# A change to a kernel

A Trainium2 kernel in raw Bass. Each change is traced through the code before it is run; then its result is given, and at the end why.

## The inputs

From the reference program:

~~~python
kernel_name = 'mk_macaron_d1_jaxref_r8_05fe4f'
~~~

The reference program's inputs, by name, type and shape:

~~~text
L0_attn_x: float32 [8, 512, 128]
L0_attn_Wq: float32 [128, 128]
L0_attn_Wk: float32 [128, 64]
L0_attn_Wv: float32 [128, 64]
L0_attn_Wo: float32 [128, 128]
L0_attn_head_scales: float32 [8]
L0_attn_head_dirs: float32 [8, 3]
L0_ffn_gate_w: float32 [16, 128]
L0_ffn_w1: float32 [16, 128, 512]
L0_ffn_w2: float32 [16, 512, 128]
~~~

## The kernel

This version passes the check below. Parts that the changes do not touch are left out, as marked.

~~~python
from contextlib import ExitStack
import numpy as np
import concourse.bass as bass
from concourse import mybir
F32 = mybir.dt.float32
BF16 = mybir.dt.bfloat16
I32 = mybir.dt.int32
ALU = mybir.AluOpType
ACT = mybir.ActivationFunctionType
X = mybir.AxisListType.X
P = 128
B, T, D = 8, 512, 128
TOKENS = B * T
TILES = TOKENS // P
TB = T // P
H, KV, HD = 8, 4, 16
G = H // KV
SINKS = 4
E, FF = 16, 512
CAP = 320
# ... lines 21 to 29 left out
MASKED = -1e30
PAYS = 4
RG = P // KV
HEADS = H + KV
SINK_FROM = 2
ST = TB - SINK_FROM
def constants():
# ... lines 37 to 39 left out
    def add(name, a):
        a = np.ascontiguousarray(a, np.float32).reshape(P, -1)
        tabs[name] = a
        cols[name] = a.shape[1]
# ... lines 44 to 55 left out
    own_kv = (row // RG == np.arange(KV)[None, :]) & (row % RG < SINKS)
# ... lines 57 to 66 left out
    own = np.where(p[None, :] <= q[:, None], 0.0, MASKED)
# ... lines 68 to 84 left out
class Count:
# ... lines 86 to 92 left out
    def value(self):
        at = self.base + self.local
        return at if self.turn is None else self.turn * self.per + at
# ... lines 96 to 98 left out
class Bank:
    def __init__(self):
        self.last = None
    def take(self, eng, i, sem, reads, wait=lambda eng, s, value: eng.wait_ge(s, value)):
        if self.last is not None:
            s, value, at = self.last
            v = value(at if isinstance(at, int) == isinstance(i, int) else i - 1)
            if not isinstance(v, int) or v > 0:
                wait(eng, s, v)
        self.last = (sem, reads, i)
    def drain(self, eng, i):
        s, value, at = self.last
        eng.wait_ge(s, value(at if isinstance(at, int) else i - 1))
def macaron(nc, x, Wq, Wk, Wv, Wo, head_scales, head_dirs, gate_w, w1, w2, out):
# ... lines 113 to 126 left out
    with ctx:
        def sb(name, shape, dt=F32):
            return ctx.enter_context(nc.sbuf_tensor(name, shape, dt))
        def sem(name):
            return ctx.enter_context(nc.semaphore(name))
        cft = sb("cft", [P, cf.shape[1]])
        cht = sb("cht", [P, ch.shape[1]], BF16)
        tab = {k: cft[:, a:b] for k, (a, b) in at.items()}
# ... lines 135 to 150 left out
        stats = sb("stats", [P, TB, 6])
        mv_b = sb("mv", [P, B, TB, 2])
        veps_b = sb("veps", [P, B, TB])
        rstd_b = sb("rstd", [P, B, TB])
        mv, veps, rstd = ([a[:, b] for b in range(B)] for a in (mv_b, veps_b, rstd_b))
        nbias = sb("nbias", [P, TB])
        xn = sb("xn", [P, TB, D])
# ... lines 158 to 160 left out
        lexp = sb("lexp", [P, TB, E])
        lsum = sb("lsum", [P, TB])
        cand = sb("cand", [P, TB, E])
        first = sb("first", [P, TB])
# ... lines 165 to 168 left out
        limit = sb("limit", [P, TB])
# ... lines 170 to 181 left out
        astats = sb("astats", [P, TB, 6])
        amv = sb("amv", [P, TB, 2])
        aveps = sb("aveps", [P, TB])
# ... lines 185 to 205 left out
        vsink = [sb(f"vsink{i}", [P, P]) for i in range(2)]
        probs = [sb(f"probs{i}", [P, KV, 2, G, P]) for i in range(2)]
        ou = sb("ou", [P, G, P])
        rden = sb("rden", [P, G, KV])
        on = sb("on", [P, D])
        oT = sb("oT", [P, P])
        sc = [ctx.enter_context(nc.psum_tensor(f"sc{i}", [P, 2, 512], F32)) for i in range(2)]
        b4, b5, b6, b7 = (ctx.enter_context(nc.psum_tensor(f"b{i}", [P, 512], F32)) for i in (4, 5, 6, 7))
        hid = [sc[0][:, 0, 0:CAP], sc[0][:, 1, 0:CAP], sc[1][:, 0, 0:CAP], sc[1][:, 1, 0:CAP]]
        yps = [b6[:, 0:CAP], b7[:, 0:CAP]]
        b7s = b7[:, 2 * D:2 * D + H * SINKS]
        tables_in = sem("tables_in")
        weights_in = sem("weights_in")
        fresh_made = sem("fresh_made")
        fresh_out = [sem("fresh_out0"), sem("fresh_out1")]
        x_in = [sem("x_in0"), sem("x_in1")]
        x_copied = sem("x_copied")
        x1_in = sem("x1_in")
        rows_in = sem("rows_in")
# ... lines 225 to 232 left out
        r_var = sem("r_var")
        r_rstd = sem("r_rstd")
        r_shift = sem("r_shift")
        r_xn = sem("r_xn")
        r_turned = sem("r_turned")
        r_xnT = sem("r_xnT")
        r_logits = sem("r_logits")
        r_diff = sem("r_diff")
# ... lines 241 to 246 left out
        scattered = [sem(f"scattered{i}") for i in range(PAYS)]
# ... lines 248 to 257 left out
        a_var = sem("a_var")
        a_rstd = sem("a_rstd")
        a_shift = sem("a_shift")
        a_xn = sem("a_xn")
# ... lines 262 to 268 left out
        a_vs = sem("a_vs")
        a_vsink = sem("a_vsink")
# ... lines 271 to 275 left out
        sink_ready = sem("sink_ready")
        nm_ready = sem("nm_ready")
# ... lines 278 to 283 left out
        st_exp = sem("st_exp")
# ... lines 285 to 291 left out
        x_added = sem("x_added")
        N_WEIGHTS = 8
        def wait(eng, s, value):
            if not isinstance(value, int) or value > 0:
                eng.wait_ge(s, value)
        def wait_apart(eng, s, value):
            if isinstance(value, int):
                return wait(eng, s, value)
            value = eng.to_reg(value)
            eng.wait_ge(tables_in, 48)
            eng.wait_ge(s, value)
        def has(i, n):
            return not isinstance(i, int) or 0 <= i < n
        def sweep(eng, step, start, lo, hi, stop, counts=()):
# ... lines 306 to 315 left out
        def sweep2(eng, step, start, lo, hi, stop, counts=()):
# ... lines 317 to 329 left out
        HALVES = (range(0, TB // 2), range(TB // 2, TB))
        LAST = 2 * B - 1
        def scattered_of(b):
            return scattered[b % PAYS], 16 * TB * ((B + b) // PAYS)
# ... lines 334 to 343 left out
        def sink_tile(b, t):
            return b * ST + t - SINK_FROM
        block = ctx.enter_context(nc.Block())
        @block.sync
        def _(sp):
# ... lines 349 to 408 left out
            for b in range(B):
                wait(sp, x1_in, 16 * b)
                sp.dma_start(xall[:, TB * b:TB * (b + 1), :], x1_b[b]).then_inc(x1_in, 16)
            for a in range(PAIRS):
                sp.dma_start(slots_p[1][a], fresh[:]).then_inc(fresh_out[1], 16)
            for b in range(B):
                sp.wait_ge(x_added, TB * (b + 1))
# ... lines 416 to 420 left out
        def _(pe):
            mm, turn = nc.tensor.matmul, nc.tensor.transpose
            bank4, bank5, bank6, bank7 = Bank(), Bank(), Bank(), Bank()
            def warm(n, into=sc[1][:, 1, :]):
                for _ in range(n):
                    mm(into, identb, cht[:, 0:512], start=True, stop=True)
# ... lines 427 to 441 stand in the diff
            def r_ranks(g, i, g_of, bank, ps, ts=range(TB)):
                n = len(ts)
                pe.wait_ge(r_onehot, g + 1)
                if bank is not None:
                    bank.take(pe, i, r_based, lambda i: g_of(i) + 1)
                mm(ps[:, 0:n * E], tab16["upto"], onehot[:, ts[0]:ts[0] + n].rearrange("p t e -> p (t e)"), start=True, stop=False, skip_group_check=True)
                for t in range(n):
                    last = mm(ps[:, E * (t + 1):E * (n + 1)].rearrange("p (t e) -> p t e", e=E), tab16["ones"],
                              onehot[:, ts[0] + t:ts[0] + t + 1, :].to_broadcast([P, n - t, E]), start=False, stop=(t == n - 1), skip_group_check=True)
                last.then_inc(r_rank, 1)
            def route_step(k):
                if has(k + 1, B):
                    r_turn(k + 1, k, lambda i: i + 1, bank4, b4, (k + 1) * TB)
                if has(k, B):
                    r_ranks(k, k, lambda i: i, bank7, b7)
                if has(k + 1, B):
                    r_logit(k + 1, k, lambda i: i + 1, bank5, b5)
            for k in range(-1, B):
                route_step(k)
            def experts(phase):
                g0 = PAIRS * phase
                def turn_in(p):
                    g = p + g0
                    wait(pe, e_rows, (max(g - 2, g0) if isinstance(p, int) else g - 2) * PC)
                    for c in range(PC):
                        pe.wait_ge(e_xn, g * PC + (c + 1))
                        last = turn(b4[:, P * c:P * (c + 1)] if c < 4 else b5[:, 0:P], en[:, c, :], ident)
# ... lines 469 to 530 left out
            def a_turn(bb, b):
                bank6.take(pe, b, a_xnT, lambda b: b + 4)
                for t in range(TB):
                    pe.wait_ge(a_xn, bb * TB + (t + 1))
                    last = turn(b6[:, P * t:P * (t + 1)], an[:, t, :], ident)
                last.then_inc(a_turned, 1)
# ... lines 537 to 555 left out
            def masks(n, t, h, maxed):
# ... lines 557 to 559 left out
                for jj in range(2):
                    bank = sc[h][:, jj, :].rearrange("p (b g q) -> p b g q", b=2, g=G)
                    mm(bank[:, lo:], identb, table[:, lo:].unsqueeze(2).to_broadcast([P, 2 - lo, G, P]),
                       start=True, stop=False, skip_group_check=True)
            def score(t, j, g):
                lo = 0 if t else P
                rows_j = slice(RG * j, RG * (j + 1))
                bank = sc[j // 2][:, j % 2, :].rearrange("p (g k) -> p g k", g=G)
# ... lines 568 to 570 left out
            def turned_score(t, j, kb):
                rows_j = slice(RG * j, RG * (j + 1))
                bank = sc[j // 2][:, j % 2, :].rearrange("p (b g q) -> p b g q", b=2, g=G)
                return mm(bank[:, kb], qkT[rows_j, t - 1 + kb, G * P:], qnT[t % 2][rows_j], start=False, stop=(kb == 1), skip_group_check=True)
            def both_scores(c, tc, k, t, h):
# ... lines 576 to 579 left out
                if fresh_half:
# ... lines 581 to 583 left out
                    wait(pe, st_exp, c * 2 - 3 + h)
                for i in range(2):
                    for jj in range(2):
                        if fresh_half:
                            last_s = score(tc, 2 * h + jj, i)
                            if i and jj:
                                last_s.then_inc(s_ready, 1)
                    for jj in range(2):
                        if old_half and (i or t):
# ... lines 593 to 601 stand in the diff
                last.then_inc(sink_ready, 1)
            def turned_sinks(k, t, b):
# ... lines 604 to 611 stand in the diff
            def values(n, t):
                pe.wait_ge(v_copied, n + 1)
                wait(pe, u_copied, n)
                wait(pe, o_normed, n)
                pe.wait_ge(st_exp, n * 2 + 2)
                first = 0 if t else 1
                for kb in range(first, 2):
                    for j in range(KV):
                        last = mm(b5[2 * HD * j:2 * HD * (j + 1), 0:G * P], vaug[:, t - 1 + kb, j, :],
                                  probs[t % 2][:, j, kb].rearrange("p g q -> p (g q)"),
                                  start=(kb == first), stop=(t < SINK_FROM and kb == 1), skip_group_check=True)
                if t < SINK_FROM:
                    last.then_inc(pv_ready, 1)
            def sink_product(t, bb):
                pe.wait_ge(ps_exp, sink_tile(bb, t) + 1)
                pe.wait_ge(a_vsink, bb + 1)
                mm(b5[:, 0:G * P], vsink[bb % 2][:, :], psT[t % 2][:, :], start=False, stop=True, skip_group_check=True).then_inc(pv_ready, 1)
# ... lines 629 to 633 left out
            def turn_out(n, b, d, t=0):
                pe.wait_ge(o_normed, n + 1)
                if t >= SINK_FROM:
                    pe.wait_ge(o_copied, n)
                else:
                    bank4.take(pe, b, o_copied, lambda b: b * TB + d + 1)
                turn(b4[:, 3 * P:4 * P], on[:, :], ident).then_inc(o_turned, 1)
            def project(n, b, d):
                pe.wait_ge(o_copied, n + 1)
                bank7.take(pe, b, x_added, lambda b: b * TB + d + 1)
                mm(b7[:, 0:D], oT[:, :], wo[:, :], start=True, stop=True).then_inc(wo_ready, 1)
# ... lines 645 to 651 stand in the diff
                    if has(k, TILES):
                        turn_qn(k, t, b)
                    if has(f, TILES):
# ... lines 655 to 666 stand in the diff
                    if has(f, TILES):
# ... lines 668 to 694 stand in the diff
                bank_t, bank_l, bank_r = Bank(), Bank(), Bank()
                r_ranks(full, B, lambda i: full, bank_r, ranks)
                turn_out(TILES - 2, B, -2)
                r_turn(late[0], B, lambda i: late[0], bank_t, turned, LAST * TB, HALVES[0])
                project(TILES - 2, B, -2)
                turn_sums(TILES - 1)
                r_logit(late[0], B, lambda i: late[0], bank_l, logits, HALVES[0])
                turn_out(TILES - 1, B, -1)
                project(TILES - 1, B, -1)
                r_ranks(late[0], B, lambda i: late[0], bank_r, ranks, HALVES[0])
                warm(6, b5[:, :])
                r_turn(late[1], B, lambda i: late[1], bank_t, turned, LAST * TB, HALVES[1])
                warm(2, b5[:, :])
                r_logit(late[1], B, lambda i: late[1], bank_l, logits, HALVES[1])
                r_ranks(late[1], B, lambda i: late[1], bank_r, ranks, HALVES[1])
            for b in range(-3, B):
                step(b)
            closing()
            pe.wait_ge(st_exp, 2 * TILES)
            pe.wait_ge(u_copied, TILES)
            bank4.drain(pe, 0)
            bank6.drain(pe, 0)
            bank7.drain(pe, 0)
            experts(1)
        @block.scalar
        def _(act):
            act.wait_ge(gw_turned, 1)
            nc.scalar.copy(gwT[:, :], b6[:, 0:E]).then_inc(gw_copied, 1)
            def normalise(n0, dst, r, nb, done, which=range(TB)):
                for t in which:
                    nc.scalar.activation(dst[:, t, :], tiles(n0 + t, 1).rearrange("p a d -> p (a d)"), ACT.Identity,
                                         scale=r[:, t:t + 1], bias=nb[:, t:t + 1]).then_inc(done, 1)
            def r_norm_wait(g):
                wait_apart(act, r_turned, min(g, LAST))
                wait_apart(act, r_shift, g + 1)
            def r_copy(g, ps=b4, ts=range(TB)):
                act.wait_ge(r_turned, g + 1)
                wait(act, r_logits, min(g, LAST))
                nc.scalar.copy(xnT[:, ts[0]:ts[-1] + 1].rearrange("p t c -> p (t c)"), ps[:, P * ts[0]:P * (ts[-1] + 1)]).then_inc(r_xnT, 1)
            def r_exps(g, ts=range(TB)):
                act.wait_ge(r_diff, g + 1)
                some = slice(ts[0], ts[-1] + 1)
                nc.scalar.activation(lexp[:, some].rearrange("p t e -> p (t e)"), ldiff[:, some].rearrange("p t e -> p (t e)"), ACT.Exp).then_inc(r_exp, 1)
            def r_pay(b, ts=range(TB)):
                act.wait_ge(*scattered_of(b))
                nc.scalar.copy(pay[b % PAYS][:, ts[0]:ts[-1] + 1, 0:D], tiles(b * TB + ts[0], len(ts))).then_inc(r_payx, 1)
            def route_step(k):
# ... lines 742 to 745 left out
                if has(k, B):
                    r_exps(k)
                    act.wait_ge(x_in[k % 2], 16 * (k // 2 + 1))
                    wait(act, scattered[k % PAYS], 16 * TB * (k // PAYS))
# ... lines 750 to 781 left out
            def qkv_copy(bb, half):
                act.wait_ge(a_qkv, bb * 2 + half + 1)
                wait(act, a_roped, bb * 2)
                ps = b6[:, :].rearrange("p (u h d) -> p u h d", u=2, d=HD)
                nc.scalar.copy(qkv[:, 2 * half:2 * half + 2], ps[:, :, 0:H + KV])
                nc.scalar.copy(vall[:, bass.ds(bb * TB + 2 * half, 2)].rearrange("p u k d -> p u (k d)"),
                               b6[:, :].rearrange("p (u c) -> p u c", u=2)[:, :, D + KV * HD:]).then_inc(a_qkv_copied, 1)
            def sums_copy(f):
                act.wait_ge(pv_ready, f + 1)
                wait(act, u_turned, f)
                nc.scalar.copy(ou[:].rearrange("p g q -> p (g q)"), b5[:, 0:G * P]).then_inc(u_copied, 1)
            def out_copy(f):
                act.wait_ge(o_turned, f + 1)
                wait(act, wo_ready, f)
                nc.scalar.copy(oT[:, :], b4[:, 3 * P:4 * P]).then_inc(o_copied, 1)
            def qk_copy(d, td):
                act.wait_ge(qk_turned, d + 1)
                nc.scalar.copy(qkT[:, td, :], b4[:, 0:3 * P]).then_inc(qk_copied, 1)
            def qn_copy(k, t):
                act.wait_ge(qn_turned, k + 1)
                nc.scalar.copy(qnT[t % 2][:].rearrange("p g q -> p (g q)"), b6[:, 0:G * P]).then_inc(qn_copied, 1)
            def exps(k, t, h):
                act.wait_ge(st_ready, k * 2 + h + 1)
                wait(act, pv_ready, k - 1)
                if t:
                    nc.scalar.activation(probs[t % 2][:, 2 * h:2 * h + 2].rearrange("p j b g q -> p j (b g q)"),
                                         sc[h][:], ACT.Exp).then_inc(st_exp, 1)
                else:
                    nc.scalar.activation(probs[0][:, 2 * h:2 * h + 2, 1].rearrange("p j g q -> p j (g q)"),
                                         sc[h][:, :, G * P:2 * G * P], ACT.Exp).then_inc(st_exp, 1)
            def sink_exps(k, t, b):
                act.wait_ge(ps_ready, sink_tile(b, t) + 1)
                wait(act, pv_ready, k - 1)
                nc.scalar.activation(psT[t % 2][:, :], b4[:, 0:G * P], ACT.Exp).then_inc(ps_exp, 1)
            def anT_copy(bb):
                act.wait_ge(a_turned, bb + 1)
                wait(act, a_qkv, bb * 2)
                nc.scalar.copy(anT[:].rearrange("p t c -> p (t c)"), b6[:, :]).then_inc(a_xnT, 1)
            def step(b):
                for t in range(TB):
                    k = b * TB + t
                    d, e, f = k + 2, k - 1, k - 2
                    td, te = (t + 2) % TB, (t - 1) % TB
# ... lines 825 to 831 stand in the diff
                        qn_copy(k, t)
                    if has(d, TILES):
                        qk_copy(d, td)
                    if t == 1 and has(b + 3, B) and b > -2:
                        a_norm_wait(b + 3)
                        normalise((b + 3) * TB, an, arstd, anbias, a_xn, (0, 1))
                    if t == 3 and has(b - 1, B):
                        r_norm_wait(b - 1 + B)
# ... lines 840 to 845 stand in the diff
                        sink_exps(k, t, b)
                    if t == 2 and has(b + 3, B):
                        anT_copy(b + 3)
                    if t < 2 and has(b + 2, B):
                        qkv_copy(b + 2, t)
                    if t == 1 and has(b + 3, B):
                        if b <= -2:
# ... lines 853 to 867 stand in the diff
                r_norm_wait(LAST)
                normalise((B - 1) * TB, xn, rstd[1], nbias, r_xn, HALVES[0])
                out_copy(TILES - 2)
                r_copy(LAST, turned, HALVES[0])
                sums_copy(TILES - 1)
                out_copy(TILES - 1)
                r_exps(LAST, HALVES[0])
                r_pay(B - 1, HALVES[0])
                r_norm_wait(LAST + 1)
                normalise((B - 1) * TB, xn, rstd[1], nbias, r_xn, HALVES[1])
                r_copy(LAST + 1, turned, HALVES[1])
                r_exps(LAST + 1, HALVES[1])
                r_pay(B - 1, HALVES[1])
# ... lines 881 to 885 left out
        def _(dve):
            v = nc.vector
            chain = Count(vec_chain)
            def link(ins, wait=wait):
                ins.then_inc(vec_chain, 1)
                wait(dve, vec_chain, chain.up())
            def mark(ins):
                ins.then_inc(vec_chain, 1)
                return chain.up()
            def need(value):
                wait(dve, vec_chain, value)
# ... lines 897 to 911 stand in the diff
            def r_shift_of(g, s, ts=range(TB)):
                dve.wait_ge(r_rstd, g + 1)
                wait(dve, r_xn, min(g, LAST) * TB)
                shift(mv[s], rstd[s], nbias, r_shift, ts)
            def r_route(g, s, n, before, ps, ts=range(TB)):
                n_ts, some = len(ts), slice(ts[0], ts[-1] + 1)
                logits = ps[:, ts[0] * E:(ts[-1] + 1) * E].rearrange("p (t e) -> p t e", e=E)
                dve.wait_ge(r_logits, g + 1)
                largest = mark(v.tensor_reduce(lmax[:, some], logits, X, ALU.max))
                need(largest)
                v.tensor_tensor(ldiff[:, some], logits, lmax[:, some].unsqueeze(2).to_broadcast([P, n_ts, E]), ALU.subtract).then_inc(r_diff, 1)
                dve.wait_ge(r_diff, g + 1)
                candidates = mark(v.scalar_tensor_tensor(cand[:, some], ldiff[:, some], 0.0, tab["descend"].unsqueeze(1).to_broadcast([P, n_ts, E]), ALU.is_equal, ALU.mult))
                need(candidates)
                chosen = mark(v.tensor_reduce(first[:, some], cand[:, some], X, ALU.max))
                need(chosen)
                v.tensor_tensor(onehot[:, some], cand[:, some], first[:, some].unsqueeze(2).to_broadcast([P, n_ts, E]), ALU.is_equal).then_inc(r_onehot, 1)
                wait(dve, scattered[s], before)
                v.tensor_copy(pay[s][:, some, MEAN], mv[n][:, some, 0])
                v.tensor_copy(pay[s][:, some, RSTD], rstd[n][:, some])
                v.tensor_copy(pay[s][:, some, TOKEN], tok_now[:, some])
                v.tensor_scalar(tok_now[:, some], tok_now[:, some], float(T), None, ALU.add)
            def r_places(g, ps=b7, ts=range(TB)):
                n_ts, some = len(ts), slice(ts[0], ts[-1] + 1)
                dve.wait_ge(r_rank, g + 1)
# ... lines 937 to 949 stand in the diff
                link(v.tensor_tensor(valid[:, some], slot[:, some], limit[:, some], ALU.is_lt))
                v.reciprocal(pay[s][:, some, WEIGHT], lsum[:, some])
                link(v.scalar_tensor_tensor(slot[:, some], slot[:, some], NOWHERE, valid[:, some], ALU.subtract, ALU.mult))
# ... lines 953 to 959 stand in the diff
            r_means(0)
            dve.wait_ge(tables_in, 48)
            fresh_ranks()
            r_shift_of(0, 0)
            r_means(1)
            r_means(2)
            r_shift_of(1, 1)
# ... lines 967 to 978 left out
            def experts(phase):
                g0 = PAIRS * phase
                def norm(p):
# ... lines 982 to 984 left out
                    for c in range(PC):
                        r = rows[:, bass.ds(p, 1), c, :].rearrange("p a w -> p (a w)")
                        v.tensor_scalar(en[:, c, :], r[:, 0:D], r[:, MEAN:MEAN + 1], r[:, RSTD:RSTD + 1], ALU.subtract, ALU.mult).then_inc(e_xn, 1)
                def copy_in(p):
# ... lines 989 to 992 left out
                    v.tensor_copy(enT[:, 4, :], b5[:, 0:P]).then_inc(e_xT, 1)
# ... lines 994 to 1015 left out
            def maxima(n, t, h):
# ... lines 1017 to 1021 left out
                for i in range(H // 2):
                    jj, g = i // G, i % G
                    head = KV * g + 2 * h + jj
                    ins = v.tensor_tensor_reduce(junk[:, head, lo:], sc[h][:, jj, 2 * P * g + lo:2 * P * (g + 1)], table[:, lo:],
# ... lines 1026 to 1037 left out
            def sink_keys(b):
                dve.wait_ge(qk_copied, b * TB + 1)
                wait(dve, sink_ready, b * ST)
# ... lines 1041 to 1043 left out
                v.tensor_tensor(ksink[:, :].rearrange("p (j s) -> p j s", s=SINKS), k0,
                                tab["sink_rows"].rearrange("p (j s) -> p j s", s=SINKS), ALU.mult).then_inc(a_ksink, 1)
            def bend(bb):
                dve.wait_ge(a_roped, bb * 2 + 2)
                q3 = qk[bb % 3][:, :, 0:H, 0:3]
                d4 = dirs[:].unsqueeze(1).to_broadcast([P, TB, H, 3])
                link(v.tensor_tensor(dprod[:], q3, d4, ALU.mult))
                link(v.tensor_reduce(dsum[:], dprod[:], X, ALU.add))
                link(v.tensor_tensor(dscaled[:], dsum[:], hs4[:].rearrange("p g j -> p (g j)").unsqueeze(1).to_broadcast([P, TB, H]), ALU.mult))
                link(v.tensor_tensor(dprod[:], dscaled[:].unsqueeze(3).to_broadcast([P, TB, H, 3]), d4, ALU.mult))
                v.tensor_tensor(q3, q3, dprod[:], ALU.add).then_inc(a_bent, 1)
            def add(n):
                dve.wait_ge(wo_ready, n + 1)
                xf = tiles(n, 1).rearrange("p a d -> p (a d)")
                v.tensor_tensor(xf, b7[:, 0:D], xf, ALU.add).then_inc(x_added, 1)
            def output(n):
                dve.wait_ge(u_turned, n + 1)
                o5 = b5[:, G * P:2 * G * P].rearrange("p (g j u d) -> p g j u d", g=G, u=2, d=HD)
                link(v.reciprocal(rden[:], o5[:, :, :, 1, 0]))
                wait(dve, o_turned, n)
                v.tensor_tensor(on[:, :].rearrange("p (j g d) -> p g j d", g=G, d=HD), o5[:, :, :, 0],
                                rden[:].unsqueeze(3).to_broadcast([P, G, KV, HD]), ALU.mult).then_inc(o_normed, 1)
            def r_means_half(h):
                dve.wait_ge(x_added, (B - 1) * TB + HALVES[h][-1] + 1)
                dve.wait_ge(r_xn, LAST * TB)
                means((B - 1) * TB, stats, mv[1], veps[1], r_var, HALVES[h])
            def a_means(bb):
                dve.wait_ge(x1_in, (bb + 1) * 16)
                wait(dve, a_xn, bb * TB)
                means(bb * TB, astats, amv, aveps, a_var)
            def sink_rows_of(b):
                dve.wait_ge(a_vs, b + 1)
                wait(dve, pv_ready, (b - 1) * TB)
                v.tensor_tensor(vsink[b % 2][:, :], b7[:, 0:P], tab["own_kv"], ALU.mult).then_inc(a_vsink, 1)
# ... lines 1078 to 1084 stand in the diff
                        shift(amv, arstd, anbias, a_shift)
                    if has(c, TILES):
                        maxima(c, tc, 0)
                    if t == 3 and b == -2:
                        dve.wait_ge(a_qkv_copied, 2)
                        rotate(v, link, 1, 0)
# ... lines 1091 to 1119 stand in the diff
                logits, ranks = sc[0][:, 0, :], sc[0][:, 1, :]
# ... lines 1121 to 1126 stand in the diff
                r_route(LAST, (B - 1) % PAYS, 1, scattered_of(B - 1)[1], logits, ts=HALVES[0])
                add(TILES - 1)
                r_means_half(1)
                r_place(LAST, (B - 1) % PAYS, ranks, HALVES[0])
                r_shift_of(LAST + 1, 1, HALVES[1])
                r_route(LAST + 1, (B - 1) % PAYS, 1, scattered_of(B - 1)[1], logits, ts=HALVES[1])
                r_place(LAST + 1, (B - 1) % PAYS, ranks, HALVES[1])
            a_means(0)
            for b in range(-3, B):
                step(b)
            closing()
            experts(1)
        @block.gpsimd
        def _(pool):
            gp = nc.gpsimd
            chain = Count(pool_chain)
            def link(ins):
                ins.then_inc(pool_chain, 1)
                pool.wait_ge(pool_chain, chain.up())
# ... lines 1146 to 1153 left out
            def rstds(g, ve, r, var, done):
                pool.wait_ge(var, g + 1)
                gp.tensor_tensor(r[:, :], ve[:, :], nhalf[:, 0], ALU.pow).then_inc(done, 1)
            def rstds_of_two(g):
                pool.wait_ge(r_var, g + 2)
                gp.tensor_tensor(rstd_b[:, g:g + 2], veps_b[:, g:g + 2], nhalf[:], ALU.pow).then_inc(r_rstd, 2)
            def scatter(g, s, phase, which=range(TB)):
                wait_apart(pool, r_slots, g + 1)
                wait_apart(pool, r_payx, g + 1)
                for t in which:
                    gp.indirect_dma_start(out=slots_d[phase], out_offset=bass.IndirectOffsetOnAxis(ap=slot_i[s][:, t:t + 1], axis=0),
                                          in_=pay[s][:, t, :], in_offset=None, bounds_check=E * CAP - 1, oob_is_err=False).then_inc(scattered[s], 16)
# ... lines 1166 to 1215 left out
            def rstds_of_half(h):
                ts = HALVES[h]
# ... lines 1218 to 1249 left out
~~~

## The check

Each version is built for the chip and then run in the instruction-level simulator with its race detector on. The run must end, and the outputs must be finite and agree with the reference within bounds. A version can fail by a data race, a semaphore race, a deadlock, NaN or inf, wrong values, a read of memory that it has not written, or a refusal by the build. The simulator fills memory that was never written with NaN and refuses most reads of bytes that still belong to an earlier tile.

## Change 1, to the kernel above

~~~diff
--- before.py
+++ after.py
@@ -427,15 +427,17 @@
             pe.wait_ge(tables_in, 48)
             bank6.take(pe, 0, gw_copied, lambda i: 1)
             turn(b6[:, 0:E], gw[:, :], ident[0:E, 0:E]).then_inc(gw_turned, 1)
+            def beside(eng, s, value):
+                pass
             def r_turn(g, i, g_of, bank, ps, normed, ts=range(TB)):
                 bank.take(pe, i, r_xnT, lambda i: g_of(i) + 1)
                 for t in ts:
                     pe.wait_ge(r_xn, normed + (t + 1))
                     last = turn(ps[:, P * t:P * (t + 1)], xn[:, t, :], ident)
                 last.then_inc(r_turned, 1)
-            def r_logit(g, i, g_of, bank, ps, ts=range(TB)):
+            def r_logit(g, i, g_of, bank, ps, ts=range(TB), free=lambda eng, s, value: eng.wait_ge(s, value)):
                 pe.wait_ge(r_xnT, g + 1)
-                bank.take(pe, i, r_diff, lambda i: g_of(i) + 1)
+                bank.take(pe, i, r_diff, lambda i: g_of(i) + 1, free)
                 for t in ts:
                     last = mm(ps[:, E * t:E * (t + 1)], xnT[:, t, :], gwT[:, :], start=(t == ts[0]), stop=(t == ts[-1]), skip_group_check=True)
                 last.then_inc(r_logits, 1)
@@ -593,9 +595,9 @@
                             last_t = turned_score(t, 2 * (1 - h) + jj, i)
                             if i and jj:
                                 last_t.then_inc(st_ready, 1)
-            def sink_scores(t, b):
+            def sink_scores(t, b, free):
                 pe.wait_ge(a_ksink, b + 1)
-                bank7.take(pe, b, nm_ready, lambda b: b * TB + t + 1)
+                bank7.take(pe, b, nm_ready, lambda b: b * TB + t + 1, free)
                 for g in range(G):
                     last = mm(b7s[:, KV * SINKS * g:KV * SINKS * (g + 1)], qkT[:, t, P * g:P * (g + 1)], ksink[:, :],
                               start=(g == 0), stop=(g == G - 1), skip_group_check=True)
@@ -604,8 +606,8 @@
                 pe.wait_ge(qn_copied, k + 1)
                 bank4.take(pe, b, ps_exp, lambda b: sink_tile(b, t) + 1)
                 mm(b4[:, 0:G * P], ksinkb[:, :, :].rearrange("p j s -> p (j s)"), qnT[t % 2][:].rearrange("p g q -> p (g q)"), start=True, stop=True).then_inc(ps_ready, 1)
-            def sink_values(b):
-                bank7.take(pe, b, a_vsink, lambda b: b + 1)
+            def sink_values(b, free):
+                bank7.take(pe, b, a_vsink, lambda b: b + 1, free)
                 pe.wait_ge(v_copied, b * TB + 1)
                 mm(b7[:, 0:P], tab["repeat"][0:SINKS, :],
                    vaug[0:SINKS, 0].rearrange("p j c -> p (j c)"), start=True, stop=True).then_inc(a_vs, 1)
@@ -645,7 +647,7 @@
             def step(b):
                 for t in range(TB):
                     k = b * TB + t
-                    c, d, e, f = k + 1, k + 2, k - 1, k - 2
+                    c, d, e, f, o = k + 1, k + 2, k - 1, k - 2, k - 3
                     tc, td, te = (t + 1) % TB, (t + 2) % TB, (t - 1) % TB
                     be, bd = b + (t - 1) // TB, b + (t + 2) // TB
                     both_scores(c, tc, k - 1, te, 0)
@@ -655,12 +657,19 @@
                         turn_sums(f)
                     if has(d, TILES):
                         turn_qk(d, td, bd, b, t + 2)
+                    free = wait
+                    if has(o, TILES):
+                        project(o, b, t - 3)
+                        free = beside
                     if t == 0 and has(b, B):
-                        sink_values(b)
-                    if has(c, TILES) and tc >= SINK_FROM:
-                        sink_scores(tc, b)
+                        sink_values(b, free)
+                        free = beside
+                    if t == 0 and has(b - 2, B):
+                        r_logit(b - 2 + B, b, lambda i: i - 2 + B, bank7, b7, free=free)
                     if t == 1 and has(b - 2, B):
                         r_ranks(b - 2 + B, b, None, None, b7)
+                    if has(c, TILES) and tc >= SINK_FROM:
+                        sink_scores(tc, b, free)
                     both_scores(c, tc, k, t, 1)
                     if has(k, TILES) and t >= SINK_FROM:
                         turned_sinks(k, t, b)
@@ -668,27 +677,24 @@
                         turn_out(f, b, t - 2, t)
                     if has(e, TILES):
                         values(e, te)
-                    if t == 2 and has(b + 3, B):
-                        a_turn(b + 3, b)
-                        if b < -1:
-                            warm(2 if b == -3 else 5)
-                    if t == 0 and has(b - 2, B):
-                        r_logit(b - 2 + B, b, lambda i: i - 2 + B, bank7, b7)
                     if t < 2 and has(b + 2, B):
                         a_project(b + 2, b, t)
                         if t == 1 and b == -2:
                             warm(5)
                     if has(e, TILES) and te >= SINK_FROM:
                         sink_product(te, be)
-                    if has(f, TILES):
-                        project(f, b, t - 2)
+                    if t == 2 and has(b + 3, B):
+                        a_turn(b + 3, b)
+                        if b < -1:
+                            warm(2 if b == -3 else 5)
                     if t == 3 and has(b - 1, B):
-                        r_turn(b - 1 + B, b, lambda i: i - 1 + B, bank4, b4, (b - 1 + B) * TB)
+                        r_turn(b - 1 + B, b, lambda i: i - 1 + B, bank6, b6, (b - 1 + B) * TB)
             def closing():
                 full, late = LAST - 1, (LAST, LAST + 1)
                 both_scores(TILES, 0, TILES - 1, TB - 1, 0)
                 r_logit(full, B, lambda i: full, bank7, b7)
                 turn_sums(TILES - 2)
+                project(TILES - 3, B, -3)
                 values(TILES - 1, TB - 1)
                 sink_product(TB - 1, B - 1)
                 turned, logits, ranks = sc[1][:, 0, :], sc[0][:, 0, :], sc[0][:, 1, :]
@@ -825,7 +831,7 @@
                     if has(f, TILES):
                         sums_copy(f)
                     if t == 0 and has(b - 2, B):
-                        r_copy(b - 2 + B)
+                        r_copy(b - 2 + B, b6)
                     if has(e, TILES):
                         exps(e, te, 1)
                     if has(k, TILES):
@@ -840,6 +846,8 @@
                         normalise((b - 1) * TB, xn, rstd[0], nbias, r_xn, (0, 1))
                     if has(k, TILES):
                         exps(k, t, 0)
+                    if t == 3 and has(b - 1, B):
+                        normalise((b - 1) * TB, xn, rstd[0], nbias, r_xn, (2, 3))
                     if has(f, TILES):
                         out_copy(f)
                     if has(k, TILES) and t >= SINK_FROM:
@@ -853,15 +861,13 @@
                             a_norm_wait(b + 3)
                             normalise((b + 3) * TB, an, arstd, anbias, a_xn, (0, 1))
                         normalise((b + 3) * TB, an, arstd, anbias, a_xn, (2, 3))
-                    if t == 3 and has(b - 1, B):
-                        normalise((b - 1) * TB, xn, rstd[0], nbias, r_xn, (2, 3))
                     if t == 0 and has(b - 2, B):
                         r_exps(b - 2 + B)
                         r_pay(b - 2)
             def closing():
                 turned = sc[1][:, 0, :]
                 sums_copy(TILES - 2)
-                r_copy(LAST - 1)
+                r_copy(LAST - 1, b6)
                 exps(TILES - 1, TB - 1, 1)
                 r_exps(LAST - 1)
                 r_pay(B - 2)
@@ -897,15 +903,20 @@
             def fresh_ranks():
                 v.tensor_copy(base[:, :], tab["base"])
                 link(v.tensor_copy(tok_now[:, :], tab["token"]))
-            def means(n0, st, m, ve, done, ts=range(TB)):
-                some = slice(ts[0], ts[-1] + 1)
+            def bn_stats(n0, st, ts):
                 for t in ts:
                     ins = v.bn_stats(st[:, t, :], tiles(n0 + t, 1).rearrange("p a d -> p (a d)"))
-                link(ins, wait_apart)
+                mark(ins)
+            def aggregate(st, m, ve, done, ts=range(TB)):
+                some = slice(ts[0], ts[-1] + 1)
+                need(chain.value())
                 for t in ts:
                     ins = v.bn_aggr(m[:, t, :], st[:, t, :])
                 link(ins)
                 v.tensor_scalar(ve[:, some], m[:, some, 1], EPS, None, ALU.add).then_inc(done, 1)
+            def means(n0, st, m, ve, done, ts=range(TB)):
+                bn_stats(n0, st, ts)
+                aggregate(st, m, ve, done, ts)
             def shift(m, r, nb, done, ts=range(TB)):
                 some = slice(ts[0], ts[-1] + 1)
                 v.scalar_tensor_tensor(nb[:, some], m[:, some, 0], -1.0, r[:, some], ALU.mult, ALU.mult).then_inc(done, 1)
@@ -937,13 +948,15 @@
                 link(v.tensor_tensor(place[:, some], ps[:, 0:n_ts * E].rearrange("p (t e) -> p t e", e=E),
                                      base[:, :].unsqueeze(1).to_broadcast([P, n_ts, E]), ALU.add))
                 v.tensor_tensor(base[:, :], ps[:, n_ts * E:(n_ts + 1) * E], base[:, :], ALU.add).then_inc(r_based, 1)
-            def r_slot(g, s, ts=range(TB)):
+            def r_own(g, ts=range(TB)):
                 some = slice(ts[0], ts[-1] + 1)
                 v.tensor_tensor(place[:, some], place[:, some], onehot[:, some], ALU.mult)
                 dve.wait_ge(r_exp, g + 1)
-                summed = mark(v.tensor_reduce(lsum[:, some], lexp[:, some], X, ALU.add))
-                v.tensor_scalar(limit[:, some], first[:, some], -float(CAP), float((E + 1) * CAP), ALU.mult, ALU.add)
-                need(summed)
+                v.tensor_reduce(lsum[:, some], lexp[:, some], X, ALU.add)
+                return mark(v.tensor_scalar(limit[:, some], first[:, some], -float(CAP), float((E + 1) * CAP), ALU.mult, ALU.add))
+            def r_slot(g, s, own, ts=range(TB)):
+                some = slice(ts[0], ts[-1] + 1)
+                need(own)
                 slotted = mark(v.tensor_reduce(slot[:, some], place[:, some], X, ALU.add))
                 doubled = mark(v.tensor_scalar(lsum[:, some], lsum[:, some], 2.0, None, ALU.mult))
                 need(slotted)
@@ -953,7 +966,7 @@
                 v.tensor_scalar(slot_i[s][:, some], slot[:, some], NOWHERE, None, ALU.add).then_inc(r_slots, 1)
             def r_place(g, s, ps=b7, ts=range(TB)):
                 r_places(g, ps, ts)
-                r_slot(g, s, ts)
+                r_slot(g, s, r_own(g, ts), ts)
             def r_means(k):
                 dve.wait_ge(x_in[k % 2], 16 * (k // 2 + 1))
                 means(k * TB, stats, mv[k], veps[k], r_var)
@@ -1078,7 +1091,7 @@
             def step(b):
                 for t in range(TB):
                     k = b * TB + t
-                    c, f = k + 1, k - 2
+                    c, f, o = k + 1, k - 2, k - 3
                     tc = (t + 1) % TB
                     if t == 0 and has(b + 3, B):
                         dve.wait_ge(a_rstd, b + 4)
@@ -1091,29 +1104,43 @@
                     if has(f, TILES):
                         output(f)
                     if t == 0 and has(b, B):
+                        dve.wait_ge(a_vs, b + 1)
+                    if t == 0 and has(b - 2, B):
+                        dve.wait_ge(r_logits, b - 2 + B + 1)
+                    if has(c, TILES) and tc >= SINK_FROM:
+                        dve.wait_ge(sink_ready, sink_tile(b, tc) + 1)
+                    if has(o, TILES):
+                        add(o)
+                    if t == 0 and has(b, B):
                         sink_rows_of(b)
                         sink_keys(b)
                     if t == 1 and has(b - 2, B):
                         r_places(b - 2 + B)
+                        owned = r_own(b - 2 + B)
                     if t == 3 and has(b - 1, B):
                         r_shift_of(b - 1 + B, 0)
-                    if t == 3 and has(b + 2, B):
-                        bend(b + 2)
                     if t == 2 and has(b - 1, B):
-                        dve.wait_ge(x_added, b * TB)
                         dve.wait_ge(r_xn, (b - 1 + B) * TB)
-                        means((b - 1) * TB, stats, mv[0], veps[0], r_var)
+                        bn_stats((b - 1) * TB, stats, (0, 1, 2))
+                    if t == 3 and has(b + 4, B):
+                        dve.wait_ge(x1_in, (b + 5) * 16)
+                        bn_stats((b + 4) * TB, astats, range(TB))
                     if has(c, TILES):
                         maxima(c, tc, 1)
                         least(c, tc, b + (t + 1) // TB)
                     if t == 1 and has(b - 2, B):
-                        r_slot(b - 2 + B, (b - 2) % PAYS)
+                        r_slot(b - 2 + B, (b - 2) % PAYS, owned)
+                    if t == 2 and has(b - 1, B):
+                        dve.wait_ge(x_added, b * TB)
+                        bn_stats((b - 1) * TB, stats, (3,))
+                        aggregate(stats, mv[0], veps[0], r_var)
                     if t == 3 and has(b + 4, B):
-                        a_means(b + 4)
+                        wait(dve, a_xn, (b + 4) * TB)
+                        aggregate(astats, amv, aveps, a_var)
+                    if t == 3 and has(b + 2, B):
+                        bend(b + 2)
                     if t == 0 and has(b - 2, B):
                         r_route(b - 2 + B, (b - 2) % PAYS, 0, scattered_of(b - 2)[1], b7)
-                    if has(f, TILES):
-                        add(f)
                 if b == B - 1:
                     r_means_half(0)
             def closing():
@@ -1121,6 +1148,7 @@
                 r_route(LAST - 1, (B - 2) % PAYS, 0, scattered_of(B - 2)[1], b7)
                 r_shift_of(LAST, 1, HALVES[0])
                 output(TILES - 2)
+                add(TILES - 3)
                 r_place(LAST - 1, (B - 2) % PAYS, ranks)
                 add(TILES - 2)
                 output(TILES - 1)
~~~

### Trace

1. The diff, in its order.
- `beside` is a wait function that does nothing. `r_logit`, `sink_scores` and `sink_values` gain a `free` argument (b7).
- PE `step`: o = k - 3. `project(o)` moves to the front of the b7 users, and `project(f)` goes. `r_logit`, `r_ranks` and `sink_scores` are reordered. `a_turn` moves later, and `r_turn` goes from b4 to b6.
- PE `closing`: `project(TILES - 3, B, -3)` is added after `turn_sums`.
- ACT: `r_copy` reads b6, and the `normalise` of (2, 3) moves earlier.
- DVE: `means` splits into `bn_stats` and `aggregate`. `r_slot` splits into `r_own` and `r_slot`.
- DVE `step`: waits on a_vs, r_logits and sink_ready come before a new `add(o)`, and `add(f)` at the end goes. `bend` and the means pieces move.
- DVE `closing`: `add(TILES - 3)` is added after `output(TILES - 2)`.

2. The b7 columns. `project` writes `b7[:, 0:D]`, columns 0 to 127. `sink_values` writes `b7[:, 0:P]`, also 0 to 127. `r_logit` writes E * TB = 64 columns, 0 to 63. `r_ranks` writes 5 * 16 = 80 columns, 0 to 79. `sink_scores` uses `b7s`, which starts at 2 * 128 = 256.

3. Does skipping the wait keep the contents apart? First trip with both: b = 1, t = 0, k = 4, o = 1. `project(1)` takes the bank after x_added >= 1 and writes 0 to 127. `free = beside`, so `sink_values(1, beside)` waits only for a_ksink-independent v_copied >= 5, then writes 0 to 127 with start=True. DVE runs `dve.wait_ge(a_vs, 2)` and then `add(1)`, which reads `b7[:, 0:D]`. It therefore gets the sink values and not the projection. The printed lines shift no columns.

4. Is that also a race? Both writes are matmuls on TensorE, and the Trainium skill's page on the PSUM buffer says matmuls start and complete in program order. The DVE read is held by a_vs, which the later matmul increments. The next take, `project(2)` at t = 1, waits a_vsink >= 2, raised by `sink_rows_of(1)` after `add(1)` on DVE. The accesses are ordered, so the effect is wrong contents.

5. A middle trip: b = 3, t = 0. `project(9)`, `sink_values(3)` and `r_logit(9)` follow each other, the last overwriting columns 0 to 63. DVE waits a_vs, r_logits >= 10, then `add(9)`, then `sink_rows_of(3)`. At t = 1 `r_ranks` follows `project(10)`; DVE waits sink_ready, raised by `sink_scores(2)` issued after `r_ranks`. The matmuls have ended before `add(10)` reads. Again ordered, with wrong contents.

6. Do these DVE waits close a cycle in the steady part? At t = 1, `sink_scores` needs a_ksink, given by `sink_keys` at t = 0, and `r_ranks` needs r_onehot, given by `r_route` at the end of t = 0. At t = 0, `r_logit` needs r_xnT from ACT `r_copy`, which needs r_turned from t = 3 of the trip before. `project(o)` needs o_copied >= o + 1, from `out_copy(f)` one step earlier. ACT `out_copy(f)` needs wo_ready >= f, which `project(f - 1)`, that is `project(o)` of the same step, meets. No cycle among these lines.

7. `bn_stats` and `aggregate`. At t = 2, tiles 0, 1, 2 of batch b - 1 have been added at the latest at t = 1 (o = 4b - 2), and `link` in `output` stands between. Tile 3 is added at t = 2 (o = 4b - 1), so `dve.wait_ge(x_added, 4b)` is met by exactly 4b adds. That count closes. `aggregate` waits on the marked chain value.

8. `r_own` marks its last instruction; `r_slot` needs that mark. In-order DVE instructions and the chain value cover `place`, `lsum` and `limit`.

9. `r_turn` on b6 uses the bank6 record, which `a_turn` at t = 2 also uses; ACT reads `b6` under r_turned. Other bank6 users (`turn_qn`, `a_project`) are partly left out, so no verdict rests there.

10. The end of the last batch. DVE `step` still ends with `if b == B - 1: r_means_half(0)`, which begins `dve.wait_ge(x_added, (B - 1) * TB + HALVES[h][-1] + 1)`. With B = 8, TB = 4, HALVES[0] = (0, 1): 28 + 1 + 1 = 30.

11. How many increments can x_added have by then? Only `add` increments it, one each, on DVE. Before the change, `add(f)` at k = 31 had f = 29, so adds 0 to 29 gave 30. Now `add(o)` at k = 31 has o = 28, so adds 0 to 28 give 29.

12. Could another line supply the thirtieth? `add(TILES - 3)` = `add(29)` stands in DVE `closing`, after `r_route(LAST - 1, ...)`, `r_shift_of(LAST, 1, HALVES[0])` and `output(TILES - 2)`. `closing()` is called after `step(7)` returns, so it is behind the wait in the same queue. The PE side agrees: `project(29)` is also in `closing`. DVE waits at 29 for 30 for ever.

13. What follows: r_var for the late half is never raised, and SP's last `sp.wait_ge(x_added, 32)` never passes. This holds on every schedule.

14. Ranking. The b7 overwrite of steps 3 to 5 would give finite wrong values, but outputs are compared only after the run ends, and it cannot end. No race was found on the printed lines. The forecast is a hang: DVE stopped on x_added >= 30 in `r_means_half(0)`.

Verdict before the run: it deadlocks (chance of passing: 2 in 100).

### Result

The version deadlocked.

~~~text
DeadlockException: Deadlock detected!
simulate(): machine quiescent with 12 timeline(s) still parked — deadlock:
  Core 0: DVE waits for an instruction of its own.
  The program has branches, so an instruction said to be still to come may never run.
  Core 0: DVE is stuck at I-6524 (EventSemaphore, just before kernel.py:908): x_added (Sem185) is 29 and must be >= 30. DVE I-6556 (TensorTensor, kernel.py:1071) would add 1, but comes 20 instructions after this wait, on the same engine; 2 more instructions would add to it.
  Core 0: PL is stuck at I-7818 (TensorTensor, kernel.py:1247): r_var (Sem120) is 15 and must be >= 16. DVE I-6531 (TensorScalarPtr, kernel.py:916) would add 1, but comes 5 instructions after I-6524, where DVE is stuck; 1 more instruction would add to it.
  Core 0: SP is stuck at I-211 (DMACopy, kernel.py:416): x_added (Sem185) is 29 and must be >= 32. DVE I-6556 (TensorTensor, kernel.py:1071) would add 1, but comes 20 instructions after I-6524, where DVE is stuck; 2 more instructions would add to it.
  Core 0: ACT is stuck at I-4257 (Activation, kernel.py:743): r_diff (Sem127) is 14 and must be >= 15. DVE I-6535 (TensorTensor, kernel.py:933) would add 1, but comes 7 ins
~~~

## Trying a fix

Steps 10 to 12 found the hang: DVE at x_added 29, needing 30. The PL, SP and ACT waits printed before the message is cut follow from it. Steps 3 to 5 found the hidden b7 overwrite; `r_logit` also overwrites the sink values. A repair needs `add(29)` first and separate columns.

~~~diff
--- before.py
+++ after.py
@@ -644,5 +644,5 @@
                 pe.wait_ge(o_copied, n + 1)
                 bank7.take(pe, b, x_added, lambda b: b * TB + d + 1)
-                mm(b7[:, 0:D], oT[:, :], wo[:, :], start=True, stop=True).then_inc(wo_ready, 1)
+                mm(b7[:, D:2 * D], oT[:, :], wo[:, :], start=True, stop=True).then_inc(wo_ready, 1)
             def step(b):
                 for t in range(TB):
@@ -666,5 +666,5 @@
                         free = beside
                     if t == 0 and has(b - 2, B):
-                        r_logit(b - 2 + B, b, lambda i: i - 2 + B, bank7, b7, free=free)
+                        r_logit(b - 2 + B, b, lambda i: i - 2 + B, bank7, b7[:, 3 * D:4 * D], free=free)
                     if t == 1 and has(b - 2, B):
                         r_ranks(b - 2 + B, b, None, None, b7)
@@ -1069,5 +1069,5 @@
                 dve.wait_ge(wo_ready, n + 1)
                 xf = tiles(n, 1).rearrange("p a d -> p (a d)")
-                v.tensor_tensor(xf, b7[:, 0:D], xf, ALU.add).then_inc(x_added, 1)
+                v.tensor_tensor(xf, b7[:, D:2 * D], xf, ALU.add).then_inc(x_added, 1)
             def output(n):
                 dve.wait_ge(u_turned, n + 1)
@@ -1141,13 +1141,12 @@
                         bend(b + 2)
                     if t == 0 and has(b - 2, B):
-                        r_route(b - 2 + B, (b - 2) % PAYS, 0, scattered_of(b - 2)[1], b7)
-                if b == B - 1:
-                    r_means_half(0)
+                        r_route(b - 2 + B, (b - 2) % PAYS, 0, scattered_of(b - 2)[1], b7[:, 3 * D:4 * D])
             def closing():
                 logits, ranks = sc[0][:, 0, :], sc[0][:, 1, :]
                 r_route(LAST - 1, (B - 2) % PAYS, 0, scattered_of(B - 2)[1], b7)
+                add(TILES - 3)
+                r_means_half(0)
                 r_shift_of(LAST, 1, HALVES[0])
                 output(TILES - 2)
-                add(TILES - 3)
                 r_place(LAST - 1, (B - 2) % PAYS, ranks)
                 add(TILES - 2)
~~~

`project(29)` needs r_diff 15, which `r_route(LAST - 1)` raises, so `add(29)` brings x_added to 30 before `r_means_half(0)`; that still precedes the `r_shift_of` needing its result. In b7, sink values keep 0 to 127, the projection takes 128 to 255, scores keep 256 to 287 and the logits of `step` take 384 to 447. Ranks reuse 0 to 79 after the sink values are read. The left-out bank6 users and the rearranged chain waits remain the main risk. Chance of passing: 82 in 100.

The patched version passed the check.

The run confirms that the patched version ends and agrees with the reference; it was not run on a chip. The patch cures the hang and keeps the later `project` and `add`. It gives up only the early place of `r_means_half(0)`, now behind `r_route(LAST - 1, ...)` and `add(TILES - 3)`. Moving the sink values instead of the projection would also part those two, but `r_ranks`, still in columns 0 to 79, would then overwrite the projection at t = 1. No run tested the b7 hunks apart from the hang's.

## Why change 1 failed

The deciding rule comes from the code and the message: a wait cannot be met by an increment behind it on its own queue. Before the change `add(f)` at k = 31 was `add(29)`, ahead of the wait.

The second fault's rule comes from the printed columns: ordered writes into one bank still destroy a result not yet read where their columns overlap. Before the change `sink_values`, `r_logit` and `sink_scores` took b7 with a wait for the earlier contents' reader, and `r_ranks` stood behind `sink_scores`.

A chip would hang as well (not run), since the Trainium skill's page on debugging hangs lists unsatisfiable semaphore waits as a cause.

The trace in hindsight. The forecast was right, and by the real cause. Steps 10 to 12 decided it, and they hold when recounted. The message bears out step 13.

Steps 3 to 5 name a second fault, the b7 overwrite. The printed code supports it, but the failing run stopped before any outputs were compared, and the passing run mended both faults together, so no run shows it alone. The patched version does not have it: the projection takes columns 128 to 255, the logits of `step` 384 to 447, and `b7s` begins at 256. Step 9 rested partly on left-out lines and gave no verdict; the patched version keeps `r_turn` on b6 and passed.

To carry over. When a software-pipelined stage is moved one step later, recount at the last trip every wait on that stage's semaphore, including those placed after the loop body, and check that the increment moved into the epilogue is not behind such a wait on the same queue. Check too that results now held longer in a PSUM bank do not share columns with the writes that follow, unless those writes wait for the reader of the results.
